# Router logits computed with the gate weights stationary, copied to SBUF and transposed back in a new step of the token pipeline

A Trainium2 kernel in raw Bass, reviewed for correctness before it was run.

## The reference

~~~python
import numpy as np
import jax
import jax.numpy as jnp
def _softmax(x, axis=-1):
    return jax.nn.softmax(x, axis=axis)
def _gelu(x):
    return jax.nn.gelu(x, approximate=True)
def _silu(x):
    return jax.nn.silu(x)
def _sigmoid(x):
    return jax.nn.sigmoid(x)
def _layernorm(x, axis=-1, eps=1e-05):
    m = jnp.mean(x, axis=axis, keepdims=True)
    v = jnp.var(x, axis=axis, keepdims=True)
    return (x - m) / jnp.sqrt(v + eps)
def _scatter_add(tgt, idx, src, axis=0):
    return tgt.at[idx].add(src)
def _segment_sum(src, seg, n):
    return jax.ops.segment_sum(src, seg, n)
kernel_name = 'mk_decoder_postln_d1_seqx_r4_ddd1af'
def setup_inputs(seed: int=0):
    np.random.seed(seed)
    _w = jnp.asarray
    def _rec_inputs():
        import jax
        import jax.numpy as jnp
        _rk = jax.random.key(seed)
        x = 7.22e-05 + 1 * jax.random.normal(jax.random.fold_in(_rk, 1), (2, 1024, 256), jnp.float32)
        _lenS = 1024 - jax.random.randint(jax.random.fold_in(_rk, 7), (2,), 0, max(1, 1024 // 4) + 1, jnp.int32)
        _lenS2 = 64 - jax.random.randint(jax.random.fold_in(_rk, 8), (2,), 0, max(1, 64 // 4) + 1, jnp.int32)
        _ctx_1024P = jax.random.normal(jax.random.fold_in(_rk, 11), (2, 16, 256), jnp.float32)
        _ctx_1024c = jax.random.dirichlet(jax.random.fold_in(_rk, 511), 0.3 * jnp.ones((16,), jnp.float32), (2, 64))
        _ctx_1024t = jnp.einsum('bsk,bkd->bsd', _ctx_1024c, _ctx_1024P)
        _ctx_1024t = _ctx_1024t * jax.lax.rsqrt(jnp.mean(jnp.square(_ctx_1024t)) + 1e-12) * 0.953939
        ctx_1024 = 4.13588e-05 + 0.999923 * (_ctx_1024t + 0.3 * jax.random.normal(jax.random.fold_in(_rk, 611), (2, 64, 256), jnp.float32))
        _validS = jnp.arange(1024)[None, :] < _lenS[:, None]
        _validS2 = jnp.arange(64)[None, :] < _lenS2[:, None]
        _causal = jnp.tril(jnp.ones((1024, 1024), dtype=bool))
        mask_Bx1xSxS2_bk1 = jnp.broadcast_to(_validS2[:, None, None, :], (2, 1, 1024, 64))
        return (x, ctx_1024, mask_Bx1xSxS2_bk1)
    x, ctx_1024, mask_Bx1xSxS2_bk1 = _rec_inputs()
    def _L0_attn_setup():
        import jax, jax.numpy as jnp
        import numpy as np
        import math
        D_MODEL = 256
        NUM_HEADS = 16
        D_HEAD = D_MODEL // NUM_HEADS
        BATCH = 4
        SEQ = 512
        def _trunc_normal(key, shape, sd):
            return sd * jax.random.truncated_normal(key, -3.0, 3.0, shape, dtype=jnp.float32)
        key = jax.random.key(seed)
        kx, kq, kk, kv, ko = jax.random.split(key, 5)
        sd = (2.0 / (NUM_HEADS * D_HEAD + D_MODEL)) ** 0.5
        x = jax.random.normal(kx, (BATCH, SEQ, D_MODEL), dtype=jnp.float32)
        WQ = _trunc_normal(kq, (NUM_HEADS, D_HEAD, D_MODEL), sd)
        WK = _trunc_normal(kk, (NUM_HEADS, D_HEAD, D_MODEL), sd)
        WV = _trunc_normal(kv, (NUM_HEADS, D_HEAD, D_MODEL), sd)
        WO = _trunc_normal(ko, (NUM_HEADS, D_MODEL, D_HEAD), sd)
        return {'x': x, 'WQ': WQ, 'WK': WK, 'WV': WV, 'WO': WO}
    _L0_attn_all = _L0_attn_setup()
    _L0_attn_in = {k: v for k, v in _L0_attn_all.items() if k in ('WQ', 'WK', 'WV', 'WO')}
    del _L0_attn_all
    def _L0_xattn_setup():
        import jax, jax.numpy as jnp
        import numpy as np
        B, S, D, H = (4, 512, 256, 16)
        HD = D // H
        key = jax.random.key(seed)
        ks = jax.random.split(key, 12)
        scale = 1.0 / np.sqrt(D)
        inp = {'queries': jax.random.normal(ks[0], (B, S, D), jnp.float32), 'keys': jax.random.normal(ks[1], (B, S, D), jnp.float32), 'values': jax.random.normal(ks[2], (B, S, D), jnp.float32), 'mask': jax.random.randint(ks[3], (B, 1, S, S), 0, 2).astype(bool), 'Wq': jax.random.normal(ks[4], (D, D), jnp.float32) * scale, 'bq': jnp.zeros((D,), jnp.float32), 'Wk': jax.random.normal(ks[5], (D, D), jnp.float32) * scale, 'bk': jnp.zeros((D,), jnp.float32), 'Wv': jax.random.normal(ks[6], (D, D), jnp.float32) * scale, 'bv': jnp.zeros((D,), jnp.float32), 'Wo': jax.random.normal(ks[7], (D, D), jnp.float32) * scale, 'bo': jnp.zeros((D,), jnp.float32)}
        return inp
    _L0_xattn_all = _L0_xattn_setup()
    _L0_xattn_in = {k: v for k, v in _L0_xattn_all.items() if k in ('Wq', 'bq', 'Wk', 'bk', 'Wv', 'bv', 'Wo', 'bo')}
    del _L0_xattn_all
    def _L0_ffn_setup():
        import jax, jax.numpy as jnp
        import numpy as np
        from jax import lax
        DIM = 256
        INTER = 128
        N_EXPERTS = 16
        TOPK = 4
        ROUTE_SCALE = 2.5
        VOCAB = 8000
        def _silu_and_mul(gu):
            gate, up = jnp.split(gu, 2, axis=-1)
            return jax.nn.silu(gate) * up
        key = jax.random.key(seed)
        ks = jax.random.split(key, 8)
        x = jax.random.normal(ks[0], (2, 128, DIM), dtype=jnp.float32)
        input_ids = jax.random.randint(ks[1], (2, 128), 0, VOCAB)
        s = 0.02
        gate_w = jax.random.normal(ks[2], (N_EXPERTS, DIM), dtype=jnp.float32) * s
        gate_b = jax.random.normal(ks[3], (N_EXPERTS,), dtype=jnp.float32) * s
        w13 = jax.random.normal(ks[4], (N_EXPERTS, 2 * INTER, DIM), dtype=jnp.float32) * s
        w2 = jax.random.normal(ks[5], (N_EXPERTS, DIM, INTER), dtype=jnp.float32) * s
        w13_s = jax.random.normal(ks[6], (2 * INTER, DIM), dtype=jnp.float32) * s
        w2_s = jax.random.normal(ks[7], (DIM, INTER), dtype=jnp.float32) * s
        return {'x': x, 'input_ids': input_ids, 'gate_w': gate_w, 'gate_b': gate_b, 'w13': w13, 'w2': w2, 'w13_s': w13_s, 'w2_s': w2_s}
    _L0_ffn_all = _L0_ffn_setup()
    _L0_ffn_in = {k: v for k, v in _L0_ffn_all.items() if k in ('input_ids', 'gate_w', 'gate_b', 'w13', 'w2', 'w13_s', 'w2_s')}
    del _L0_ffn_all
    return {'x': x, 'ctx_1024': ctx_1024, 'mask_Bx1xSxS2_bk1': mask_Bx1xSxS2_bk1, 'L0_attn_WQ': _L0_attn_in['WQ'], 'L0_attn_WK': _L0_attn_in['WK'], 'L0_attn_WV': _L0_attn_in['WV'], 'L0_attn_WO': _L0_attn_in['WO'], 'L0_xattn_Wq': _L0_xattn_in['Wq'], 'L0_xattn_bq': _L0_xattn_in['bq'], 'L0_xattn_Wk': _L0_xattn_in['Wk'], 'L0_xattn_bk': _L0_xattn_in['bk'], 'L0_xattn_Wv': _L0_xattn_in['Wv'], 'L0_xattn_bv': _L0_xattn_in['bv'], 'L0_xattn_Wo': _L0_xattn_in['Wo'], 'L0_xattn_bo': _L0_xattn_in['bo'], 'L0_ffn_input_ids': _L0_ffn_in['input_ids'], 'L0_ffn_gate_w': _L0_ffn_in['gate_w'], 'L0_ffn_gate_b': _L0_ffn_in['gate_b'], 'L0_ffn_w13': _L0_ffn_in['w13'], 'L0_ffn_w2': _L0_ffn_in['w2'], 'L0_ffn_w13_s': _L0_ffn_in['w13_s'], 'L0_ffn_w2_s': _L0_ffn_in['w2_s']}
def reference(x, ctx_1024, mask_Bx1xSxS2_bk1, L0_attn_WQ, L0_attn_WK, L0_attn_WV, L0_attn_WO, L0_xattn_Wq, L0_xattn_bq, L0_xattn_Wk, L0_xattn_bk, L0_xattn_Wv, L0_xattn_bv, L0_xattn_Wo, L0_xattn_bo, L0_ffn_input_ids, L0_ffn_gate_w, L0_ffn_gate_b, L0_ffn_w13, L0_ffn_w2, L0_ffn_w13_s, L0_ffn_w2_s):
    import jax
    import jax.numpy as jnp
    def _L0_attn_ref(x, WQ, WK, WV, WO):
        import jax, jax.numpy as jnp
        import numpy as np
        import math
        D_MODEL = 256
        NUM_HEADS = 16
        D_HEAD = D_MODEL // NUM_HEADS
        BATCH = 4
        SEQ = 512
        def _trunc_normal(key, shape, sd):
            return sd * jax.random.truncated_normal(key, -3.0, 3.0, shape, dtype=jnp.float32)
        Q = jnp.einsum('bsd,hkd->bhsk', x, WQ)
        K = jnp.einsum('bsd,hkd->bhsk', x, WK)
        V = jnp.einsum('bsd,hkd->bhsk', x, WV)
        d_k = Q.shape[-1]
        scores = jnp.einsum('bhqd,bhkd->bhqk', Q, K) / math.sqrt(d_k)
        seq_len = x.shape[-2]
        causal = jnp.tril(jnp.ones((seq_len, seq_len), dtype=bool))
        scores = jnp.where(causal, scores, -jnp.inf)
        probs = jax.nn.softmax(scores, axis=-1)
        attn = jnp.einsum('bhqk,bhkv->bhqv', probs, V)
        return jnp.einsum('bhsv,hdv->bsd', attn, WO)
    def _L0_xattn_ref(queries, keys, values, mask, Wq, bq, Wk, bk, Wv, bv, Wo, bo):
        import jax, jax.numpy as jnp
        import numpy as np
        B, S, D, H = (4, 512, 256, 16)
        HD = D // H
        b, sq, d = queries.shape
        def split_heads(x):
            return x.reshape(b, x.shape[1], H, HD).transpose(0, 2, 1, 3)
        q = split_heads(queries @ Wq + bq)
        k = split_heads(keys @ Wk + bk)
        v = split_heads(values @ Wv + bv)
        scores = jnp.einsum('bhqd,bhkd->bhqk', q, k) / jnp.sqrt(jnp.float32(HD))
        scores = jnp.where(mask, jnp.float32(-1000000000000000.0), scores)
        attn = jax.nn.softmax(scores, axis=-1)
        ctx = jnp.einsum('bhqk,bhkd->bhqd', attn, v)
        ctx = ctx.transpose(0, 2, 1, 3).reshape(b, sq, d)
        return ctx @ Wo + bo
    def _L0_ffn_ref(x, input_ids, gate_w, gate_b, w13, w2, w13_s, w2_s):
        import jax, jax.numpy as jnp
        import numpy as np
        from jax import lax
        DIM = 256
        INTER = 128
        N_EXPERTS = 16
        TOPK = 4
        ROUTE_SCALE = 2.5
        VOCAB = 8000
        def _silu_and_mul(gu):
            gate, up = jnp.split(gu, 2, axis=-1)
            return jax.nn.silu(gate) * up
        B, S, D = x.shape
        xt = x.reshape(-1, D)
        T = xt.shape[0]
        scores = jax.nn.sigmoid(xt.astype(jnp.float32) @ gate_w.T)
        biased = scores + gate_b
        _, idx = lax.top_k(biased, TOPK)
        w = jnp.take_along_axis(scores, idx, axis=-1)
        w = w / jnp.sum(w, axis=-1, keepdims=True)
        w = w * ROUTE_SCALE
        comb = jnp.zeros((T, N_EXPERTS), jnp.float32)
        comb = comb.at[jnp.arange(T)[:, None], idx].add(w)
        comb = comb.astype(x.dtype)
        def expert_body(y, args):
            w13_e, w2_e, c_e = args
            h = _silu_and_mul(xt @ w13_e.T)
            return (y + c_e[:, None] * (h @ w2_e.T), None)
        y, _ = lax.scan(expert_body, jnp.zeros_like(xt), (w13, w2, comb.T))
        y = y + _silu_and_mul(xt @ w13_s.T) @ w2_s.T
        return y.astype(x.dtype).reshape(B, S, D)
    x = _layernorm(x + _L0_attn_ref(x, L0_attn_WQ, L0_attn_WK, L0_attn_WV, L0_attn_WO), axis=-1)
    x = _layernorm(x + _L0_xattn_ref(x, ctx_1024, ctx_1024, mask_Bx1xSxS2_bk1, L0_xattn_Wq, L0_xattn_bq, L0_xattn_Wk, L0_xattn_bk, L0_xattn_Wv, L0_xattn_bv, L0_xattn_Wo, L0_xattn_bo), axis=-1)
    x = _layernorm(x + _L0_ffn_ref(x, L0_ffn_input_ids, L0_ffn_gate_w, L0_ffn_gate_b, L0_ffn_w13, L0_ffn_w2, L0_ffn_w13_s, L0_ffn_w2_s), axis=-1)
    return x
_drawn_inputs = setup_inputs
def setup_inputs(seed=0):
    import zlib
    import numpy as np
    out = dict(_drawn_inputs(seed))
    spreads = {'L0_xattn_bq': (0.0, 0.1),
     'L0_xattn_bk': (0.0, 0.8),
     'L0_xattn_bv': (0.0, 0.1),
     'L0_xattn_bo': (0.0, 0.1)}
    factors = {'L0_ffn_gate_w': 4.459,
     'L0_ffn_gate_b': 7.869,
     'L0_ffn_w13': 3.779,
     'L0_ffn_w2': 3.809,
     'L0_ffn_w13_s': 4.859,
     'L0_ffn_w2_s': 4.837}
    for name, (base, spread) in spreads.items():
        noise = np.random.default_rng([zlib.crc32(name.encode()), seed]).standard_normal(out[name].shape)
        drawn = base * np.exp(spread * noise) if base else spread * noise
        out[name] = jnp.asarray(drawn.astype(out[name].dtype))
    for name, factor in factors.items():
        out[name] = (out[name] * factor).astype(out[name].dtype)
    return out
~~~

## The kernel before

This version passed the check below.

Parts that the change does not touch are left out, as marked.

~~~python
from contextlib import ExitStack
import concourse.bass as bass
from concourse import mybir
F32 = mybir.dt.float32
F32R = mybir.dt.float32r
BF16 = mybir.dt.bfloat16
U8 = mybir.dt.uint8
I32 = mybir.dt.int32
U32 = mybir.dt.uint32
ALU = mybir.AluOpType
ACT = mybir.ActivationFunctionType
AX = mybir.AxisListType
P = 128
B, S, D, H, DH = 2, 1024, 256, 16, 16
KC = D // P
T = B * S
NT = T // P
TB = S // P
S2 = 64
E, TOPK, INTER = 16, 4, 128
XR = D + E + TOPK + 1
REGION = T + P
ROWS = E * REGION + (E - 1) * P
NBK = T * TOPK // P + E - 1
XB, XB4 = 8, 4
YB = 16
PASSES = ((0, 0), (0, 1), (1, 0))
ROUTE_SCALE = 2.5
EPS = 1e-5
SCALE = DH ** -0.5
NEG = -1e30
MASKED = -4e15
HG = 4
NG = B * H // HG
GB = H // HG
VW = DH + 1
HS = 32
SPLIT_Q = (0, 1, 2, 0, 1, 0)
SPLIT_K = (0, 0, 0, 1, 1, 2)
KR = len(SPLIT_Q) * DH
KM = KR + 3
CH = 512
NC = S // CH
GROUPS = (4, 4, 4, 4)
NGR = len(GROUPS)
FIRST = [sum(GROUPS[:q]) for q in range(NGR + 1)]
GMAX = max(GROUPS)
CHUNKS_OF = [[c for c in range(T // CH) if FIRST[q] < 4 * c + 4 <= FIRST[q + 1]] for q in range(NGR)]
GROUP_OF = [[q for q in range(NGR) if FIRST[q] < 4 * c + 4 and FIRST[q + 1] > 4 * c] for c in range(T // CH)]
PIECES = 3
EARLY = 3
NB1 = 32
assert -(-(FIRST[EARLY] * P * TOPK - E * (P - 1)) // P) >= NB1
A_JOBS = []
# ... lines 55 to 60 left out
NA = len(A_JOBS)
B_JOBS = [(c, j, pr) for c in range(NC) for j in range((c + 1) * CH // P) for pr in range(2)]
NB = len(B_JOBS)
A_SLOTS = 17
A_BANKS = (1, 7, 0)
NEXT_A = {17: (0,), 18: (1,), 20: (2,), 21: (3, 4), 22: (5,), 23: (6, 7)}
A_HEAD = sum(len(v) for v in NEXT_A.values())
NV = NB // 2
C0 = CH // P
DIAG = [n for n, (c, j, _) in enumerate(B_JOBS) if P * j >= CH * c]
ND = len(DIAG)
R_SLOT = 14
# ... lines 73 to 92 left out
        if n % 2 and n >= 3:
            out.append(("V", (n - 3) // 2))
        if n == 2 * C0 + 1:
            out.append(("O", 0))
    return out
def vector_order(g):
    out = step_order(g)
    if ("M", 0) not in out:
        return out
    m = out.index(("M", 0))
    early = [s for s in out[:m] if s[0] == "A2"]
    return [s for s in out[:m] if s[0] != "A2"] + [out[m]] + early + out[m + 1:]
LAGS = {"S": 0, "T": 2, "V": 4, "N": 4, "P": 5, "O": 5, "Y": 6, "Z": 7, "X": 8, "L": 9, "R": 9, "M": 10, "Q": 10,
        "W": 11, "K": 12, "I": 12}
SHARED_STEPS = (("G", 3, 0), ("G", 4, 1), ("G", 5, 2), ("G", 5, 3), ("E", 5, 0), ("D", 6, 0), ("E", 6, 1), ("A", 6, 0),
                ("D", 7, 1), ("A", 7, 1), ("B", 7, 0), ("G", 8, 4), ("G", 8, 5), ("G", 9, 6), ("G", 9, 7), ("E", 10, 2),
                ("D", 10, 2), ("U", 11, 0), ("E", 11, 3), ("A", 11, 2))
def x_order():
    out, waiting = [], []
    ends = {2 * FIRST[q + 1] - 1: q for q in range(NGR)}
    for step in range(2 * NT + LAGS["I"]):
        for kind, lag in LAGS.items():
            n = step - lag
            if kind in "STV":
                if 0 <= n < 2 * NT:
# ... lines 118 to 125 left out
        if step - LAGS["I"] in ends:
            q = ends[step - LAGS["I"]]
            waiting += [(q, t, k) for t in range(FIRST[q], FIRST[q + 1]) for k in range(TOPK)]
        for kind, after, c in SHARED_STEPS:
            if step == 2 * NT - 1 + after:
# ... lines 131 to 139 left out
def build(nc, a, out, qk_parts, l_dram, slots, sums_of, marks):
    with ExitStack() as ctx:
        def sb(name, shape, dt):
            return ctx.enter_context(nc.sbuf_tensor(name, shape, dt))
        def sem(name):
            return ctx.enter_context(nc.semaphore(name))
        def wait(eng, s, value):
            if not isinstance(value, int) or value > 0:
                eng.wait_ge(s, value)
# ... lines 149 to 184 left out
        ox = ct[:, 2048:2560].rearrange("p (u d) -> p u d", u=2)
        oTx = ct[:, 2560:3072].rearrange("p (u o s) -> p u o s", u=2, o=2)
        pTx = ct[:, 3072:4096].rearrange("p (u r s) -> p u r s", u=2, r=4)
        sg = ct[:, 0:1024].rearrange("p (u s) -> p u s", u=2)
        hT = ct[:, 1024:2048].rearrange("p (u s) -> p u s", u=2)
        gsil = ct[:, 0:384].rearrange("p (u s) -> p u s", u=3)
        hblk = ct[:, 384:768].rearrange("p (u s) -> p u s", u=3)
        yb = xT[:].rearrange("p c t -> p (c t)")[:, 0:YB * D].rearrange("p (u d) -> p u d", u=YB)
        wqkv_mem = sb("w_qkv", [P, KC * 3 * D], F32)
        wqkv = wqkv_mem[:, :].rearrange("p (c n) -> p c n", c=KC)
        bv = wqkv_mem[:, 0:D]
        bo = wqkv_mem[:, D:2 * D]
        marked = wqkv_mem[:, 0:(NBK + 1) * (E + 1)]
        late = on_mem[:, 0:240]
        st3 = late[:, 0:96].rearrange("p (t n) -> p t n", t=NT)
        mv3 = late[:, 96:128].rearrange("p (t n) -> p t n", t=NT)
        ve3, rstd3, nmr3 = (late[:, 128 + 16 * i:144 + 16 * i] for i in range(3))
        root = late[:, 176:240].rearrange("p (i t) -> p i t", t=NT)
        ohb = marked.rearrange("p (b e) -> p b e", e=E + 1)
        mask_words = wqkv_mem[:, 2 * D:2 * D + NT * S2 // 4].bitcast(mybir.dt.uint32)
        mask8 = mask_words.bitcast(U8).rearrange("p (t k) -> p t k", t=NT)
        mask = wqkv_mem[:, 3 * D:3 * D + NT * S2 // 2].bitcast(BF16).rearrange("p (t k) -> p t k", t=NT)
        w_mem = sb("w_o1_xqkv", [P, 2048], F32)
        wo1 = w_mem[:, 0:512].rearrange("p (c n) -> p c n", c=GB // 2)
        wxq, wxk, wxv = (w_mem[:, 512 * i:512 * i + 512].rearrange("p (c n) -> p c n", c=KC) for i in (1, 2, 3))
# ... lines 210 to 298 left out
        ps = ctx.enter_context(nc.psum_tensor("ps", [P, 8, CH], F32))
# ... lines 300 to 345 left out
        V_BANKS = (6, 7, 6, 7, 6, 2, 3, 4)
        QK = [(b, o, t) for b in range(B) for o in range(2) for t in range(2)]
        NQK, NVJ = len(QK), NT // 2
# ... lines 349 to 364 left out
        XO = x_order()
        BLOCKS = block_steps()
        routed = []
        PADS_AT, LATE_AT, TURN_AT, ADD_AT = 10, 27, 16, 38
# ... lines 369 to 372 left out
        KV_TILES = (5, 15)
        LN3_BASE = 2 * NT
        ADDS = ((0, 4), (4, 2), (6, 2), (8, 4), (12, 2), (14, 2))
        FINAL8 = NB1 + E
        FINAL12 = (FIRST[3] * P * TOPK + E * (P - 1)) // P
        LINES_AT = {60: 0, 64: 1, 72: 2, 76: 3}
        LINE_ADD = 60
# ... lines 380 to 382 left out
        STATS_END = [3 * LN3_BASE + sum(2 * n + 1 for _, n in ADDS[:c + 1]) for c in range(len(ADDS))]
        W_TILE, W_LAG = 4, 4
        W_ACT, W_POOL = NT - W_TILE, NT - W_TILE - W_LAG
        SHARED = E
# ... lines 387 to 556 left out
        def _(pool):
            nc.gpsimd.memset(ks[KR:P], 1.0).then_inc(filled, 1)
            pool.wait_ge(filled, 1)
            for r in range(2):
                sums = DH * (1 - r)
                nc.gpsimd.memset(v_pairs[:, :, r, :, sums:sums + DH], 0.0).then_inc(filled, 1)
            pool.wait_ge(filled, 3)
            for r in range(2):
                sums = DH * (1 - r)
                nc.gpsimd.memset(v_pairs[:, :, r, :, sums:sums + 1], 1.0).then_inc(filled, 1)
            nc.gpsimd.memset(nmx[:], 3e38).then_inc(filled, 1)
            nc.gpsimd.memset(half[:], -0.5).then_inc(filled, 1)
            for n in range(NQK):
                pool.wait_ge(part_b, n + 1)
                nc.gpsimd.tensor_tensor(parts[:, n % 2, 2, :], rest[:, n % 2, :], parts[:, n % 2, 1, :],
                                        ALU.subtract).then_inc(part_c, 1)
                g = n - 4
                if 0 <= g < 3:
                    pool.wait_ge(v_kept, NVJ // B)
                    nc.gpsimd.tensor_copy(vg[:, g], v_all[:, 0:TB, HG * g:HG * g + HG, :]).then_inc(vg_ready, 1)
            pool.wait_ge(stored[0], 16 * 4)
            pool.wait_ge(stored[1], 16 * 4)
            pool.wait_ge(part_c, NQK)
            nc.gpsimd.memset(rl, 0.0).then_inc(filled, 1)
            pool.wait_ge(filled, 8)
            zero = nc.gpsimd.to_reg(0.0)
            def cut(g, n):
                pool.wait_ge(b_exp, g * NB + n + 1)
                diag = pt[:, n % 4, :, 0:P]
                nc.gpsimd.affine_select(diag, diag, [[0, 2], [1, P]], ALU.is_ge, zero, base=0,
                                        channel_multiplier=-1).then_inc(b_cut, 1)
            def normalise(g):
                pool.wait_ge(l_spread[g % 2], 64 * (g // 2 + 1))
                nc.gpsimd.tensor_tensor(on[:, g, :], on[:, g, :], rl[:, g % 2, :], ALU.mult).then_inc(o_scaled, 1)
                if g % 2:
                    pool.wait_ge(o_scaled, g + 1)
                    nc.gpsimd.tensor_tensor(on[:, g, :], on[:, g, :], on[:, g - 1, :], ALU.add).then_inc(o_done, 1)
            for g in range(NG):
                for n in DIAG[:2 * C0]:
                    cut(g, n)
                if 1 <= g < NG - 2:
                    n = g + 2
                    pool.wait_ge(pv_done, NV * g)
                    pool.wait_ge(v_kept, NVJ)
                    nc.gpsimd.tensor_copy(vg[:, n % 3], v_all[:, n // GB * TB:n // GB * TB + TB,
                                                             n % GB * HG:n % GB * HG + HG, :]).then_inc(vg_ready, 1)
# ... lines 603 to 606 left out
            normalise(NG - 2)
            pool.wait_ge(vg_ready, NG)
            pool.wait_ge(pv_done, NV * NG)
            nc.gpsimd.memset(vbd, 0.0).then_inc(filled, 1)
            for d in range(2):
                pool.wait_ge(filled, 9 + d)
                nc.gpsimd.memset(vbd[S2 * d:S2 * d + S2, :, :, VW * d + DH:VW * d + VW], 1.0).then_inc(filled, 1)
            def power(n):
                pool.wait_ge(ln_chain, 3 * n + 3)
                nc.gpsimd.tensor_tensor(rstd[:, n % 4:n % 4 + 1], ve[:, n % 4:n % 4 + 1], half[:],
                                        ALU.pow).then_inc(ln_pow, 1)
            def w_low(e):
                pool.wait_ge(w_hi, 2 * e + 2)
                for raw, high, low in zip(raw_of(e), part_of(e, 0), part_of(e, 1)):
                    nc.gpsimd.tensor_tensor(low, raw, high, ALU.subtract).then_inc(w_lo, 1)
            def x_low(c):
                pool.wait_ge(xs_hi, c + 1)
                pool.wait_ge(r_logit, GROUP_OF[c][-1] + 1)
                nc.gpsimd.tensor_tensor(xs_l[:, :, CH * c:CH * c + CH], xT[:, :, CH * c:CH * c + CH],
                                        xs_h[:, :, CH * c:CH * c + CH], ALU.subtract).then_inc(xs_lo, 1)
            for t in range(NT):
                power(t)
                if t >= W_TILE + W_LAG:
                    w_low(t - W_TILE - W_LAG)
            pool.wait_ge(xq_ready, 8)
            nc.gpsimd.memset(biased, -3e38).then_inc(filled, 1)
            pool.wait_ge(ld_late, 16 * 16)
            for kind, n in XO:
                if kind == "S" and n < NT:
                    pool.wait_ge(xT_kept, n + 1)
                    nc.gpsimd.tensor_tensor(x[:, n, :], x[:, n, :], bo, ALU.add).then_inc(bo_added, 1)
                if kind == "S" and n % 2 and W_POOL + n // 2 <= E:
# ... lines 639 to 645 left out
                if kind == "C":
                    q, t, k = n
                    if (t, k) == (FIRST[q], 0):
                        pool.wait_ge(r_index, q + 1)
                        pool.wait_ge(r_comb, q + 1)
                        pool.wait_ge(ln_done, NT + FIRST[q + 1])
                    pool.indirect_dma_start(
                        slots, bass.IndirectOffsetOnAxis(ridx[:, t, k:k + 1].bitcast(U32), 0),
                        xe[:, t, :], None).then_inc(scattered[q], 16)
            for b in range(NBK):
                u, kept = kept_by(b)
                pool.wait_ge(yb_kept[u], kept)
                pool.indirect_dma_start(sums_of, bass.IndirectOffsetOnAxis(idxs[:, b:b + 1].bitcast(U32), 0),
                                        yb[:, b % YB, :], None).then_inc(landed[b % YB], 16)
        @block.scalar
        def _(act):
            def part_a_of(n):
# ... lines 663 to 665 left out
                src = ps[:, 2 + 2 * (n % 2):4 + 2 * (n % 2), :].rearrange("p a b -> p (a b)")
                nc.scalar.activation(parts[:, n % 2, 0, :], src, ACT.Copy).then_inc(part_a, 1)
            for n in range(NQK):
                part_a_of(n)
                act.wait_ge(resid, n + 1)
                nc.scalar.activation(parts[:, n % 2, 1, :], rest[:, n % 2, :], ACT.Copy).then_inc(part_b, 1)
            act.wait_ge(m_T, 1)
            nc.scalar.activation(mrow[:], ps[0:3 * HG * TB, 0, 0:64].bitcast(BF16), ACT.Copy).then_inc(m_row, 1)
            act.wait_ge(stored[0], 16 * 4)
            act.wait_ge(stored[1], 16 * 4)
            act.wait_ge(part_c, NQK)
            def group(g, order):
                for kind, n in order:
                    if kind == "B":
                        c, j, pr = B_JOBS[n]
                        w = CH * (c + 1) - max(CH * c, P * j)
                        act.wait_ge(b_ready, g * NB + n + 1)
                        wait(act, pv_done, g * NV + ((n - 4) // 2 + 1))
                        nc.scalar.activation(pt[:, n % 4, :, 0:w], ps[:, 2 + 2 * (n % 2):4 + 2 * (n % 2), 0:w],
                                             ACT.Exp, scale=SCALE).then_inc(b_exp, 1)
                    if kind in ("O", "Op"):
                        act.wait_ge(pv_done, g * NV + (C0 if kind == "O" else 0))
                        gi = g if kind == "O" else g - 1
                        nc.scalar.activation(on[:, gi, CH * n:CH * n + CH], ps[:, 6, :], ACT.Copy).then_inc(o_kept, 1)
                    if kind == "M":
                        act.wait_ge(m_T, g + 2)
                        wait(act, m_loaded, g * 48 + 48)
                        nc.scalar.activation(mrow[:], ps[0:3 * HG * TB, 0, 0:64].bitcast(BF16),
                                             ACT.Copy).then_inc(m_row, 1)
            for g in range(NG):
                group(g, step_order(g))
            act.wait_ge(pv_done, NG * NV)
            nc.scalar.activation(on[:, NG - 1, CH:S], ps[:, 6, :], ACT.Copy).then_inc(o_kept, 1)
            act.wait_ge(ld_late, 16 * 16)
            act.wait_ge(b_ready, NB * NG)
            def w_high(e):
                act.wait_ge(ld_ws if e == SHARED else ld_we[e // 4], 32)
                for raw, high in zip(raw_of(e), part_of(e, 0)):
                    nc.scalar.activation(high, raw, ACT.Copy).then_inc(w_hi, 1)
            for t in range(NT + 1):
                if W_TILE <= t < NT:
                    w_high(t - W_TILE)
                if t < NT:
                    act.wait_ge(xT_ready, t + 1)
                    nc.scalar.activation(xT[:, :, P * t:P * t + P],
                                         ps[:, 2 + t % 2, 0:D].rearrange("p (c s) -> p c s", c=KC),
                                         ACT.Copy).then_inc(xT_kept, 1)
                if t and t % 4 == 0:
                    for o in range(2):
# ... lines 715 to 718 left out
            def shared(c):
                act.wait_ge(g_ready, c + 1)
                wait(act, h_done, c - 1)
                nc.scalar.activation(sg[:, c % 2, :], ps[:, c % 2, :], ACT.Silu).then_inc(g_silu, 1)
                act.wait_ge(h_done, c + 1)
                wait(act, moe_y, c - 1)
                if c == 0:
                    act.wait_ge(xo_ready, 2 * NT)
                if c == 1:
                    act.wait_ge(y_ready, 2 * NT)
                nc.scalar.activation(hs[c % 2][:, 0], hT[:, c % 2, :], ACT.Copy).then_inc(h_hi, 1)
            def x_high(c):
                act.wait_ge(xT_kept, NT + 4 * c + 4)
                act.wait_ge(xs_ready, 2 * (4 * c + 4))
                nc.scalar.activation(xs_h[:, :, CH * c:CH * c + CH], xT[:, :, CH * c:CH * c + CH],
                                     ACT.Copy).then_inc(xs_hi, 1)
            def move_y(c):
                act.wait_ge(moe_y, c + 1)
                for u in range(2):
                    nc.scalar.activation(kept_y[c - 2][:, 2 * u:2 * u + 2].rearrange("p t d -> p (t d)"),
                                         ps[:, c % 2 + 2 * u, :], ACT.Copy).then_inc(y_moved, 1)
            for kind, n in XO:
                if kind == "S":
# ... lines 742 to 747 left out
                if kind == "T":
# ... lines 749 to 751 left out
                    nc.scalar.activation(pTx[:, n % 2].rearrange("p r s -> p (r s)"), ps[:, 2 + n % 2, :],
                                         ACT.Copy).then_inc(xpT_kept, 1)
                if kind == "O":
                    act.wait_ge(xoT_ready, n + 1)
                    if n >= 2:
                        act.wait_ge(y_ready, NT + n - 1)
                    nc.scalar.activation(oTx[:, n % 2].rearrange("p o s -> p (o s)"), ps[:, 5, 0:D],
                                         ACT.Copy).then_inc(xo_kept, 1)
                if kind == "Z":
                    act.wait_ge(ln_shift, n + 1)
                    nc.scalar.activation(x[:, n, :], x[:, n, :], ACT.Identity, bias=nmr[:, n % 4:n % 4 + 1],
                                         scale=rstd[:, n % 4:n % 4 + 1]).then_inc(ln_done, 1)
                if kind == "X":
                    act.wait_ge(xT_ready, NT + n + 1)
                    nc.scalar.activation(xT[:, :, P * n:P * n + P],
                                         ps[:, 7, 0:D].rearrange("p (c s) -> p c s", c=KC),
                                         ACT.Copy).then_inc(xT_kept, 1)
                if kind == "L":
                    act.wait_ge(r_logit, n + 1)
                    size = GROUPS[n]
                    nc.scalar.activation(score[:, FIRST[n]:FIRST[n + 1], :],
                                         ps[:, 7, D:D + size * E].rearrange("p (t e) -> p t e", t=size),
                                         ACT.Exp, scale=-1.0).then_inc(r_kept, 1)
                    for c in CHUNKS_OF[n]:
                        x_high(c)
                if kind == "E":
                    shared(n)
                if kind == "A" and n >= 2:
                    move_y(n)
            move_y(3)
            for kind, b in BLOCKS:
                if kind == "T":
# ... lines 784 to 788 left out
                    nc.scalar.activation(xsp[b % 3][:, 0].rearrange("p k s -> p (k s)"), ps[:, b % 2, 0:D],
                                         ACT.Copy).then_inc(xb_hi, 1)
                if kind == "U":
                    act.wait_ge(gu_ready, b + 1)
# ... lines 793 to 797 left out
                if kind == "H":
# ... lines 799 to 801 left out
                    else:
                        act.wait_ge(moe_y, 4)
                    nc.scalar.activation(hsp[:, b % 3, 0], ps[:, 4 + b % 2, 0:P], ACT.Copy).then_inc(hb_hi, 1)
                if kind == "D" and kept_by(b)[0] == 0:
                    act.wait_ge(yb_ready, b + 1)
# ... lines 807 to 820 left out
        def _(dve):
# ... lines 822 to 825 left out
            def group(g, order):
                for kind, n in order:
                    if kind in ("A", "A2"):
# ... lines 829 to 831 left out
                        if n == 0:
                            wait(dve, m_chain, ga * 4)
                        nc.vector.tensor_reduce(nmx[:, c, h0:h0 + nh, i],
                                                ps[:, A_BANKS[n % 3], 0:w * nh].rearrange("p (h k) -> p h k", h=nh),
                                                axis=AX.X, op=ALU.max, negate=True).then_inc(a_max, 1)
                    if kind == "R":
                        recip(g - 1, (g - 1) % 3)
                    if kind == "M":
# ... lines 840 to 843 left out
                        dve.wait_ge(m_chain, base + 1)
                        wait(dve, m_T, g + 1)
                        nc.vector.tensor_copy(mparts[:, 0, :], nm[:, 0, :]).then_inc(m_chain, 1)
                        dve.wait_ge(m_chain, base + 2)
# ... lines 848 to 890 left out
            def norm_stats(n, src, t, slot):
                if not isinstance(n, int) or n >= 4:
                    dve.wait_ge(ln_done, n - 3)
                nc.vector.tensor_tensor(x[:, t, :], src, x[:, t, :], ALU.add).then_inc(ln_in, 1)
                dve.wait_ge(ln_in, n + 1)
                nc.vector.bn_stats(st[:, slot, :], x[:, t, :]).then_inc(ln_chain, 1)
                dve.wait_ge(ln_chain, n * 3 + 1)
# ... lines 898 to 928 left out
            def link(instruction, n=1):
                instruction.then_inc(r_chain, 1)
                steps[0] += n
                dve.wait_ge(r_chain, steps[0])
            def norm_shift(n, slot):
                dve.wait_ge(ln_pow, n + 1)
                nc.vector.scalar_tensor_tensor(nmr[:, slot:slot + 1], mv[:, slot, 0:1], -1.0, rstd[:, slot:slot + 1],
                                               ALU.mult, ALU.mult).then_inc(ln_shift, 1)
            def route_scores(q):
                tiles = slice(FIRST[q], FIRST[q + 1])
                if q == 0:
                    dve.wait_ge(filled, 12)
                dve.wait_ge(r_kept, q + 1)
                link(nc.vector.tensor_scalar(score[:, tiles], score[:, tiles], 1.0, None, ALU.add))
                link(nc.vector.reciprocal(score[:, tiles], score[:, tiles]))
                link(nc.vector.tensor_tensor(biased[:, tiles, 0:E], score[:, tiles],
                                             gb[:].unsqueeze(1).to_broadcast([P, GROUPS[q], E]), ALU.add))
            def route_pick(q):
                tiles = slice(FIRST[q], FIRST[q + 1])
                end = FIRST[q + 1] - 1
                for t in range(FIRST[q], end):
                    nc.vector.max(top8[:, t, :], biased[:, t, 0:E]).then_inc(r_chain, 1)
                link(nc.vector.max(top8[:, end, :], biased[:, end, 0:E]), GROUPS[q])
                link(nc.vector.memset(top8[:, tiles, TOPK:8], -3e38))
                for t in range(FIRST[q], end):
# ... lines 954 to 979 left out
            def slot_rows(q):
# ... lines 981 to 985 left out
                for i in range(size - 1):
                    nc.vector.max(rtop[:, FIRST[q] + i, :], vrow[:, i, :]).then_inc(r_chain, 1)
                link(nc.vector.max(rtop[:, end, :], vrow[:, size - 1, :]), size)
                if q >= 1:
# ... lines 990 to 995 left out
            ROUND = float(3 * 2 ** 22)
            def blocks_in(out_, counts, shift):
# ... lines 998 to 1000 left out
                link(nc.vector.tensor_scalar(out_, scratch[:, 0:n], -ROUND, None, ALU.add))
            def run_sums(n, shifts, at):
                for i, s in enumerate(shifts):
                    src, dst = running[(at + i) % 2], running[(at + i + 1) % 2]
# ... lines 1005 to 1041 left out
            def late_table(part):
                n = 3 * E
                ends = running[0][:, 2 * E:2 * E + n]
                if part == 0:
                    dve.wait_ge(r_index, NGR)
                    blocks_in(bounds2[:, E:4 * E], totals, P / 2 - 0.5)
                if part == 1:
# ... lines 1049 to 1074 left out
                    experts_of(n + 1)
                if part == 8:
                    rows_of(n + 1)
                if part == 9:
                    dve.wait_ge(r_turned, 1)
                    table_of()
                    nc.vector.memset(ended[:, 0:1], 1.0).then_inc(r_table, 1)
            def keep_table(blocks, turned):
                nc.vector.tensor_copy(tabrow[:, blocks], turned[:, blocks]).then_inc(tab_in, 1)
            def x_low(c):
                dve.wait_ge(xs_hi, c + 1)
                dve.wait_ge(xs_lo, c)
                dve.wait_ge(r_logit, GROUP_OF[c][-1] + 1)
                nc.vector.tensor_tensor(xs_l[:, :, CH * c:CH * c + CH], xT[:, :, CH * c:CH * c + CH],
                                        xs_h[:, :, CH * c:CH * c + CH], ALU.subtract).then_inc(xs_lo, 1)
            def shared(c):
                dve.wait_ge(g_silu, c + 1)
                wait(dve, h_hi, c - 1)
                wait(dve, h_lo, c - 1)
                nc.vector.tensor_tensor(hT[:, c % 2, :], ps[:, 2 + c % 2, :], sg[:, c % 2, :],
                                        ALU.mult).then_inc(h_done, 1)
                dve.wait_ge(h_hi, c + 1)
                wait(dve, moe_y, c - 1)
                nc.vector.tensor_tensor(hs[c % 2][:, 1], hT[:, c % 2, :], hs[c % 2][:, 0],
                                        ALU.subtract).then_inc(h_lo, 1)
            def add_shared(c):
                dve.wait_ge(moe_y, c + 1)
                for q in GROUP_OF[c]:
                    dve.wait_ge(scattered[q], 16 * TOPK * GROUPS[q])
                for i in range(4):
                    t = 4 * c + i
                    nc.vector.tensor_tensor(x[:, t, :], y_of(c, i), x[:, t, :], ALU.add).then_inc(y_added, 1)
            for kind, n in XO:
                if kind == "S":
                    s3 = ps[:, n % 2, :].rearrange("p (h k) -> p h k", h=8)
                    dve.wait_ge(xs_ready, n + 1)
                    nc.vector.tensor_reduce(mxx[:, n % 2, :], s3, axis=AX.X, op=ALU.max).then_inc(xs_max, 1)
                    dve.wait_ge(xs_max, n + 1)
                    if n >= 2:
# ... lines 1114 to 1155 left out
            def add_kept(t):
                q = max(q for q in range(NGR) if FIRST[q] <= t)
                dve.wait_ge(scattered[q], 16 * TOPK * GROUPS[q])
                dve.wait_ge(y_moved, (t - 8) // 2 + 1)
                nc.vector.tensor_tensor(x[:, t, :], kept_y[t // 4 - 2][:, t % 4, :], x[:, t, :], ALU.add).then_inc(y_added, 1)
            added = [0]
            def add_line(i):
                u, k = i // TOPK, i % TOPK
                dve.wait_ge(ld_line[u], 16)
                dve.wait_ge(y_added, 2 * u + 2)
                wait(dve, acc_in, added[0])
                nc.vector.tensor_tensor(x[:, 2 * u:2 * u + 2], x[:, 2 * u:2 * u + 2], lineb[u][:, k], ALU.add)\
                  .then_inc(acc_in, 1)
# ... lines 1169 to 1280 left out
        def _(pe):
# ... lines 1282 to 1396 left out
            for t in range(NT + 4):
                if t < NT:
                    if t >= 2:
                        pe.wait_ge(ln_in, t - 1)
                    pe.wait_ge(o_done, (t // TB + 1) * GB // 2)
                    for q in range(GB // 2):
# ... lines 1403 to 1407 left out
                if 0 <= s < NT:
                    pe.wait_ge(ln_done, s + 1)
                    if s >= 2:
                        pe.wait_ge(xT_kept, s - 1)
                    transpose_x(s, 2 + s % 2)
                s -= 1
                if s >= 0 and s % 4 == 3:
                    pe.wait_ge(xT_kept, s + 1)
                    for o in range(2):
                        if s >= 4:
# ... lines 1418 to 1448 left out
            def ranks(q):
# ... lines 1450 to 1467 left out
                                     start=False, stop=False)
                last = nc.tensor.matmul(rank, ones, slot_base[:, 0:size * E].rearrange("p (t e) -> p t e", t=size),
                                        start=False, stop=True)
                if q >= 1:
                    last = nc.tensor.matmul(ps[:, 5, D + GMAX * E:D + (GMAX + 1) * E], ones, msum[:, q], start=True,
                                            stop=True)
                last.then_inc(r_rank, 1)
            pe.wait_ge(ln_in, NT)
            pe.wait_ge(xT_kept, NT)
            pe.wait_ge(kv_kept, 20)
            pe.wait_ge(xq_kept, 8)
            pe.wait_ge(mask_ready, 1)
            tiles, logits = 0, 0
            for kind, n in XO:
                if kind == "S":
                    t, o = n // 2, n % 2
                    if n >= 2:
                        pe.wait_ge(xs_sub, n - 1)
                    nc.tensor.matmul(ps[:, n % 2, :], q2[:, o, P * t:P * t + P],
                                     kbd[:, o, t // TB].rearrange("p h k -> p (h k)"), start=True, stop=False)
                    nc.tensor.matmul(ps[:, n % 2, :], identb[:], mask[:, t, :].unsqueeze(1).to_broadcast([P, 8, S2]),
                                     start=False, stop=True).then_inc(xs_ready, 1)
                if kind == "T":
                    pe.wait_ge(xp_exp, n + 1)
                    if n >= 2:
# ... lines 1493 to 1507 left out
                if kind == "P":
                    pe.wait_ge(xo_norm, n + 1)
                    if n >= 1:
                        pe.wait_ge(xo_kept, n)
                    oT_turned[0] = n + 1
                    wait(pe, r_index, ranked[0])
                    for o in range(2):
                        last = nc.tensor.transpose(ps[:, 5, P * o:P * o + P], ox[:, n % 2, P * o:P * o + P], identf[:])
                    last.then_inc(xoT_ready, 1)
                if kind == "Y":
                    pe.wait_ge(xo_kept, n + 1)
                    if n >= 1:
                        pe.wait_ge(ln_in, NT + n)
                    for o in range(2):
                        last = nc.tensor.matmul(ps[:, 6, 0:D], oTx[:, n % 2, o, :], wxo[:, o, :],
                                                start=(o == 0), stop=(o == 1))
                    last.then_inc(y_ready, 1)
                if kind == "X":
                    pe.wait_ge(ln_done, NT + n + 1)
                    if n >= 1:
                        pe.wait_ge(xT_kept, NT + n)
                        wait(pe, r_kept, logits)
                    tiles = n + 1
                    transpose_x(n, 7)
                if kind == "L":
                    pe.wait_ge(xT_kept, NT + FIRST[n + 1])
                    pe.wait_ge(xT_kept, NT + tiles)
                    logits = n + 1
                    for t in range(FIRST[n], FIRST[n + 1]):
                        at = D + E * (t - FIRST[n])
                        for k in range(KC):
                            last = nc.tensor.matmul(ps[:, 7, at:at + E], xT[:, k, P * t:P * t + P],
                                                    gw[:, k, :], start=(k == 0), stop=(k == KC - 1))
                    last.then_inc(r_logit, 1)
                if kind == "G":
                    project(n // 2, n % 2)
                if kind == "U":
                    pe.wait_ge(r_table, 1)
                    pe.wait_ge(xo_kept, oT_turned[0])
                    pe.wait_ge(r_index, ranked[0])
                    nc.tensor.transpose(ps[0:2, 5, 0:P], tabF, identf[:]).then_inc(r_turned, 1)
                if kind == "D":
                    down(n)
                if kind == "K":
                    ranks(n)
# ... lines 1553 to 1555 left out
            for kind, b in BLOCKS:
# ... lines 1557 to 1590 left out
                if kind == "H":
# ... lines 1592 to 1595 left out
                        pe.wait_ge(xo_norm, NT)
                    else:
                        pe.wait_ge(r_index, NGR)
                    nc.tensor.transpose(ps[:, 4 + b % 2, 0:P], hblk[:, b % 3, :], identf[:]).then_inc(hb_T, 1)
                if kind == "D":
                    pe.wait_ge(hb_lo, b + 1)
                    if b >= 2:
                        pe.wait_ge(yb_kept[kept_by(b - 2)[0]], kept_by(b - 2)[1])
                    elif b == 0:
                        pe.wait_ge(ln_in, 2 * NT)
                    else:
                        pe.wait_ge(xT_kept, 2 * NT)
                        pe.wait_ge(r_kept, NGR)
                    for n, (hp, wp) in enumerate(PASSES):
                        last = nc.tensor.matmul(ps[:, 6 + b % 2, 0:D], hsp[:, b % 3, hp, :],
                                                w2s[:, bass.ds(expert[b], 1), wp, :],
                                                start=(n == 0), stop=(n == 2))
                    last.then_inc(yb_ready, 1)
            pe.wait_ge(xb_lo, NBK)
            pe.wait_ge(hb_done, NBK)
            pe.wait_ge(hb_lo, NBK)
            for b in (NBK - 2, NBK - 1):
                pe.wait_ge(yb_kept[kept_by(b)[0]], kept_by(b)[1])
            for c, (t, n) in enumerate(ADDS):
                if c == 0:
# ... lines 1621 to 1631 left out
def kernel(**inputs):
# ... lines 1633 to 1679 left out
    for name, v in data.items():
        v = np.ascontiguousarray(v)
        arrays["in_" + name] = v
        aps[name] = nc.dram_tensor("in_" + name, v.shape, mybir.dt.from_np(v.dtype), kind="ExternalInput").ap()
    out = nc.dram_tensor("out_tokens", (P, NT, D), F32, kind="ExternalOutput").ap()
    qk_parts = nc.dram_tensor("qk_parts", (2, B, 2, 3, P, S), BF16, kind="Internal").ap()
    l_dram = nc.dram_tensor("row_sums", (2, NG, HG, S), F32, kind="Internal").ap()
    slots = nc.dram_tensor("expert_slots", (ROWS, XR), F32, kind="Internal").ap()
    sums_of = nc.dram_tensor("expert_outputs", (TOPK * T + (2 * E - 1) * P, D), F32, kind="Internal").ap()
    marks = nc.dram_tensor("block_marks", (NBK + 1, E + 1), F32, kind="Internal").ap()
# ... lines 1690 to 1694 left out
~~~

## The change

The router product used each 128-token tile of `xT` as the stationary operand and streamed only 16 gate columns past it. The new version keeps `gw` stationary and streams 256 tokens per matmul, so a group of four tiles needs four matmuls into banks 6 and 7. The scalar engine copies the `[E, 256]` halves to SBUF. A new step `J`, one pipeline step later, transposes them back to token-major logits in bank 7 for the exponential. `r_logit` and `r_kept` now count two events per group, and the waits on them are rescaled.

~~~diff
--- before.py
+++ after.py
@@ -101,9 +101,9 @@
         return out
     m = out.index(("M", 0))
     early = [s for s in out[:m] if s[0] == "A2"]
     return [s for s in out[:m] if s[0] != "A2"] + [out[m]] + early + out[m + 1:]
-LAGS = {"S": 0, "T": 2, "V": 4, "N": 4, "P": 5, "O": 5, "Y": 6, "Z": 7, "X": 8, "L": 9, "R": 9, "M": 10, "Q": 10,
+LAGS = {"S": 0, "J": 10, "T": 2, "V": 4, "N": 4, "P": 5, "O": 5, "Y": 6, "Z": 7, "X": 8, "L": 9, "R": 10, "M": 10, "Q": 10,
         "W": 11, "K": 12, "I": 12}
 SHARED_STEPS = (("G", 3, 0), ("G", 4, 1), ("G", 5, 2), ("G", 5, 3), ("E", 5, 0), ("D", 6, 0), ("E", 6, 1), ("A", 6, 0),
                 ("D", 7, 1), ("A", 7, 1), ("B", 7, 0), ("G", 8, 4), ("G", 8, 5), ("G", 9, 6), ("G", 9, 7), ("E", 10, 2),
                 ("D", 10, 2), ("U", 11, 0), ("E", 11, 3), ("A", 11, 2))
@@ -193,8 +193,9 @@
         wqkv_mem = sb("w_qkv", [P, KC * 3 * D], F32)
         wqkv = wqkv_mem[:, :].rearrange("p (c n) -> p c n", c=KC)
         bv = wqkv_mem[:, 0:D]
         bo = wqkv_mem[:, D:2 * D]
+        turned_logits = (vg_flat[0:E, 2816:3072], wqkv_mem[0:E, 1280:1536])
         marked = wqkv_mem[:, 0:(NBK + 1) * (E + 1)]
         late = on_mem[:, 0:240]
         st3 = late[:, 0:96].rearrange("p (t n) -> p t n", t=NT)
         mv3 = late[:, 96:128].rearrange("p (t n) -> p t n", t=NT)
@@ -620,9 +621,9 @@
                 for raw, high, low in zip(raw_of(e), part_of(e, 0), part_of(e, 1)):
                     nc.gpsimd.tensor_tensor(low, raw, high, ALU.subtract).then_inc(w_lo, 1)
             def x_low(c):
                 pool.wait_ge(xs_hi, c + 1)
-                pool.wait_ge(r_logit, GROUP_OF[c][-1] + 1)
+                pool.wait_ge(r_logit, 2 * GROUP_OF[c][-1] + 1)
                 nc.gpsimd.tensor_tensor(xs_l[:, :, CH * c:CH * c + CH], xT[:, :, CH * c:CH * c + CH],
                                         xs_h[:, :, CH * c:CH * c + CH], ALU.subtract).then_inc(xs_lo, 1)
             for t in range(NT):
                 power(t)
@@ -766,9 +767,13 @@
                     nc.scalar.activation(xT[:, :, P * n:P * n + P],
                                          ps[:, 7, 0:D].rearrange("p (c s) -> p c s", c=KC),
                                          ACT.Copy).then_inc(xT_kept, 1)
                 if kind == "L":
-                    act.wait_ge(r_logit, n + 1)
+                    act.wait_ge(r_logit, 2 * n + 1)
+                    nc.scalar.activation(turned_logits[0], ps[0:E, 6, D:2 * D], ACT.Copy)
+                    nc.scalar.activation(turned_logits[1], ps[0:E, 7, D:2 * D], ACT.Copy).then_inc(r_kept, 1)
+                if kind == "J":
+                    act.wait_ge(r_logit, 2 * n + 2)
                     size = GROUPS[n]
                     nc.scalar.activation(score[:, FIRST[n]:FIRST[n + 1], :],
                                          ps[:, 7, D:D + size * E].rearrange("p (t e) -> p t e", t=size),
                                          ACT.Exp, scale=-1.0).then_inc(r_kept, 1)
@@ -937,9 +942,9 @@
             def route_scores(q):
                 tiles = slice(FIRST[q], FIRST[q + 1])
                 if q == 0:
                     dve.wait_ge(filled, 12)
-                dve.wait_ge(r_kept, q + 1)
+                dve.wait_ge(r_kept, 2 * q + 2)
                 link(nc.vector.tensor_scalar(score[:, tiles], score[:, tiles], 1.0, None, ALU.add))
                 link(nc.vector.reciprocal(score[:, tiles], score[:, tiles]))
                 link(nc.vector.tensor_tensor(biased[:, tiles, 0:E], score[:, tiles],
                                              gb[:].unsqueeze(1).to_broadcast([P, GROUPS[q], E]), ALU.add))
@@ -1083,9 +1088,9 @@
                 nc.vector.tensor_copy(tabrow[:, blocks], turned[:, blocks]).then_inc(tab_in, 1)
             def x_low(c):
                 dve.wait_ge(xs_hi, c + 1)
                 dve.wait_ge(xs_lo, c)
-                dve.wait_ge(r_logit, GROUP_OF[c][-1] + 1)
+                dve.wait_ge(r_logit, 2 * GROUP_OF[c][-1] + 1)
                 nc.vector.tensor_tensor(xs_l[:, :, CH * c:CH * c + CH], xT[:, :, CH * c:CH * c + CH],
                                         xs_h[:, :, CH * c:CH * c + CH], ALU.subtract).then_inc(xs_lo, 1)
             def shared(c):
                 dve.wait_ge(g_silu, c + 1)
@@ -1476,9 +1481,9 @@
             pe.wait_ge(xT_kept, NT)
             pe.wait_ge(kv_kept, 20)
             pe.wait_ge(xq_kept, 8)
             pe.wait_ge(mask_ready, 1)
-            tiles, logits = 0, 0
+            tiles, logits, turned, sums = 0, 0, 0, 0
             for kind, n in XO:
                 if kind == "S":
                     t, o = n // 2, n % 2
                     if n >= 2:
@@ -1517,28 +1522,40 @@
                 if kind == "Y":
                     pe.wait_ge(xo_kept, n + 1)
                     if n >= 1:
                         pe.wait_ge(ln_in, NT + n)
+                    wait(pe, r_kept, 2 * logits - 1)
+                    sums = n + 1
                     for o in range(2):
                         last = nc.tensor.matmul(ps[:, 6, 0:D], oTx[:, n % 2, o, :], wxo[:, o, :],
                                                 start=(o == 0), stop=(o == 1))
                     last.then_inc(y_ready, 1)
                 if kind == "X":
                     pe.wait_ge(ln_done, NT + n + 1)
                     if n >= 1:
                         pe.wait_ge(xT_kept, NT + n)
-                        wait(pe, r_kept, logits)
+                        wait(pe, r_kept, max(2 * logits - 1, 2 * turned))
                     tiles = n + 1
                     transpose_x(n, 7)
                 if kind == "L":
                     pe.wait_ge(xT_kept, NT + FIRST[n + 1])
                     pe.wait_ge(xT_kept, NT + tiles)
                     logits = n + 1
-                    for t in range(FIRST[n], FIRST[n + 1]):
-                        at = D + E * (t - FIRST[n])
+                    pe.wait_ge(ln_in, NT + sums)
+                    wait(pe, r_kept, 2 * turned)
+                    for half_at in range(2):
+                        t = FIRST[n] + 2 * half_at
                         for k in range(KC):
-                            last = nc.tensor.matmul(ps[:, 7, at:at + E], xT[:, k, P * t:P * t + P],
-                                                    gw[:, k, :], start=(k == 0), stop=(k == KC - 1))
+                            last = nc.tensor.matmul(ps[0:E, 6 + half_at, D:2 * D], gw[:, k, :],
+                                                    xT[:, k, P * t:P * t + 2 * P], start=(k == 0), stop=(k == KC - 1))
+                    last.then_inc(r_logit, 1)
+                if kind == "J":
+                    turned = n + 1
+                    pe.wait_ge(r_kept, 2 * n + 1)
+                    pe.wait_ge(xT_kept, NT + tiles)
+                    for i in range(GROUPS[n]):
+                        last = nc.tensor.transpose(ps[:, 7, D + E * i:D + E * i + E],
+                                                   turned_logits[i // 2][:, P * (i % 2):P * (i % 2) + P], identf[0:E, 0:E])
                     last.then_inc(r_logit, 1)
                 if kind == "G":
                     project(n // 2, n % 2)
                 if kind == "U":
@@ -1604,9 +1621,9 @@
                     elif b == 0:
                         pe.wait_ge(ln_in, 2 * NT)
                     else:
                         pe.wait_ge(xT_kept, 2 * NT)
-                        pe.wait_ge(r_kept, NGR)
+                        pe.wait_ge(r_kept, 2 * NGR)
                     for n, (hp, wp) in enumerate(PASSES):
                         last = nc.tensor.matmul(ps[:, 6 + b % 2, 0:D], hsp[:, b % 3, hp, :],
                                                 w2s[:, bass.ds(expert[b], 1), wp, :],
                                                 start=(n == 0), stop=(n == 2))
~~~

## The check

The check is the build for the chip, then a run in the instruction-level simulator with its race detector on. The run must end, and the outputs must be finite and agree with the reference within bounds. The ways it can end:

A. it passes
B. a data race: two accesses to the same memory (SBUF, PSUM or DRAM) that nothing orders, a PSUM bank conflict among them
C. a semaphore race: a wait that different increments can meet, or an increment or clear that is not ordered with a wait and can change what the wait sees
D. deadlock or hang: instructions wait on each other for ever, whether the build finds the cycle, the simulator stops, or the run times out
E. NaN or inf turns up in an output or on the way
F. wrong values: finite, but they differ from the reference by more than the check allows
G. a read of memory that was never written or still holds another tile's data, or an access out of bounds
H. the build refuses the kernel: no space, an operand or instruction that the hardware rules do not allow, or a check of the builder such as low-precision accumulation
I. the chip stops the program with an error

## The review, before the run

**Shapes and layout.** `gw[:, k, :]` against 256 columns of `xT` gives `[16, 256]`, which fits `ps[0:E, 6 + half_at, D:2 * D]`. Each transpose takes `[16, 128]` with `identf[0:E, 0:E]` and yields `[128, 16]` at `D + E * i`. The index `turned_logits[i // 2]` with column `P * (i % 2)` restores tile order. Safe.

**Bank 6.** Y writes columns 0:D and DVE reads them. L waits `pe.wait_ge(ln_in, NT + sums)`, so DVE has finished. The next Y waits `r_kept >= 2 * logits - 1`. Block D(0) follows J(3), which has waited for `r_kept` 7. Safe.

**Bank 7.** L waits for `xT_kept` and for `2 * turned`. J waits for `2 * n + 1`. X waits for the larger of the two counts. Each accumulation group opens and closes without another group between its matmuls. Safe.

**Counts.** `r_kept` goes L(0)=1, J(0)=2, up to J(3)=8. `route_scores` waits for `2 * q + 2`, and R moved to lag 10, after J. `r_logit` follows the same pattern, and both `x_low` versions wait for the L event. Safe.

**Scratch.** `turned_logits[1]` starts at column 1280, where `mask` ends. It overlaps `marked` (80 * 17 = 1360 columns) in 1280:1360. That is safe if the last blocks of `marked` are written only after group 3 is routed, which the elided code must ensure. The `vg_flat` tail cannot be checked here. A rewrite of `turned_logits` by L(q) waits for `r_logit` 2q+1, after J(q-1).

**First ACT copy.** The copy to `turned_logits[0]` carries no increment; the next copy's increment stands for both. ScalarE is strict FIFO, so this is probably accepted. It is still unlike the visible ACT code, where every activation increments something.

**Step classification.** `J` must reach the per-group branch of `x_order`, which is elided. If it fell into a per-tile branch, `GROUPS[n]` would fail at n = 4.

**Order of J against the shared expert: least trust.** The ACT block was split in the middle. After the Exp, the unchanged lines `for c in CHUNKS_OF[n]: x_high(c)` now sit under `if kind == "J"`. So `xs_hi` for a chunk comes only after `act.wait_ge(r_logit, 2 * n + 2)`, that is, after PE's J(n).

With NT = 16, `ends` holds 7, 15, 23 and 31:

- L(3) has lag 9 and falls at step 40.
- J(3) has lag 10 and falls at step 41.
- `("G", 9, 6)` and `("G", 9, 7)` fall at step 31 + 9 = 40, appended after that step's LAGS kinds.

PE therefore runs L(3), `project(3, 0)`, `project(3, 1)`, and only then J(3).

`project(3, ...)` multiplies the split tokens of chunk 3, which is tiles 12 to 15. `CHUNKS_OF[3]` is `[3]`, so `x_high(3)` belongs to group 3. The projection's body is elided, but it must wait for `xs_hi` or `xs_lo` to reach 4, and `x_low(3)` itself waits for `xs_hi` 4. The cycle is:

- PE at G(6) waits for chunk 3's split.
- The split waits for ACT's `x_high(3)`, which sits behind `r_logit >= 8`.
- `r_logit` 8 is incremented by PE's J(3), which is behind G(6) in PE's queue.

L(3) brings `r_logit` only to 7. Before the change `x_high(3)` followed L(3), which preceded G(6) in PE order, so the tight schedule worked. Chunk 2 is safe: J(2) is at step 33 and G(4) at step 39. Chunks 0 and 1 have more room. `SHARED_STEPS` was not moved with the new step.

**Numerics.** The same products are followed by an fp32 copy and a transpose through the identity. No concern.

Chances: A 6%, B 10%, C 1%, D 74%, E 1%, F 2%, G 2%, H 4%, I 0%.

Forecast: D

## The result

The version deadlocked.

~~~text
DeadlockException: Deadlock detected!
simulate(): machine quiescent with 21 timeline(s) still parked — deadlock:
  core 0 I-10631: parked on DeviceAcquire { device: Engine { engine: PE, component: WAIT_STAGE }, role: OTHER, parts: DeviceParts { mask: 65535, mode: 0 } }
  core 0 I-10631: parked on SemWait { wait: SyncWait { sync_type: semaphore, id: 194, ant_name: Some("xs_lo"), wait_mode: sem_ge_imm, wait_value: Some(4), wait_reg: None }, receive_overhead_ns: 29 }
  core 0 I-10632: parked on DeviceAcquire { device: Engine { engine: PE, component: WAIT_STAGE }, role: OTHER, parts: DeviceParts { mask: 65535, mode: 0 } }
  core 0 I-10633: parked on DeviceAcquire { device: Engine { engine: PE, component: WAIT_STAGE }, role: OTHER, parts: DeviceParts { mask: 65535, mode: 0 } }
  core 0 I-10634: parked on DeviceAcquire { device: Engine { engine: PE, component: WAIT_STAGE }, role: OTHER, parts: DeviceParts { mask: 65535, mode: 0 } }
  core 0 I-10635: parked on DeviceAcquire { device: Engine { engine: PE, component: WAIT_STAGE }, role: OTHER, parts: DeviceParts { mask: 65535, mode: 0 } }
  core 0 I-10636: parked on DeviceAcquire { device: Engine { engine: PE, component: WAIT_STAGE }, role: OTHER, parts: DeviceParts { mask: 65535, mode: 0 } }
  core 0 I-10639: parked on DeviceAcquire { device: Engine { engine: PE, component: WAIT_STAGE }, role: OTHER, parts: DeviceParts { mask: 65535, mode: 0 } }
  core 0 I-1961: parked on SemWait { wait: SyncWait { sync_type: semaphore, id: 178, ant_name: Some("r_index"), wait_mode: sem_ge_imm, wait_value: Some(4), wait_reg: None }, receive_overhead_ns: 8 }
  core 0 I-3433: parked on SemWait { wait: SyncWait { sync_type: semaphore, id: 174, ant_name: Some("r_logit"), wait_mode: sem_ge_imm, wait_value: Some(8), wait_reg: None }, receive_overhead_ns: 8 }
  core 0 I-3435: parked on DeviceAcquire { device: Engine { engine: Activation, component: WAIT_STAGE }, role: OTHER, parts: DeviceParts { mask: 65535, mode: 0 } }
  core 0 I-378: parked on SemWait { wait: SyncWait { sync_type: semaphore, id: 187, ant_name: Some("tab_in"), wait_mode: sem_ge_imm, wait_value: Some(1), wait_reg: None }, receive_overhead_ns: 0 }
  core 0 I-6049: parked on SemWait { wait: SyncWait { sync_type: semaphore, id: 172, ant_name: Some("r_kept"), wait_mode: sem_ge_imm, wait_value: Some(8), wait_reg: None }, receive_overhead_ns: 7 }
  core 0 I-6051: parked on DeviceAcquire { device: Engine { engine: DVE, component: WAIT_STAGE }, role: OTHER, parts: DeviceParts { mask: 65535, mode: 0 } }
[cut]
~~~

## The repair

A later version passed the same check. Against the failing version:

~~~diff
--- before.py
+++ after.py
@@ -99,19 +99,19 @@
     out = step_order(g)
     if ("M", 0) not in out:
         return out
     m = out.index(("M", 0))
     early = [s for s in out[:m] if s[0] == "A2"]
     return [s for s in out[:m] if s[0] != "A2"] + [out[m]] + early + out[m + 1:]
 LAGS = {"S": 0, "J": 10, "T": 2, "V": 4, "N": 4, "P": 5, "O": 5, "Y": 6, "Z": 7, "X": 8, "L": 9, "R": 10, "M": 10, "Q": 10,
         "W": 11, "K": 12, "I": 12}
 SHARED_STEPS = (("G", 3, 0), ("G", 4, 1), ("G", 5, 2), ("G", 5, 3), ("E", 5, 0), ("D", 6, 0), ("E", 6, 1), ("A", 6, 0),
-                ("D", 7, 1), ("A", 7, 1), ("B", 7, 0), ("G", 8, 4), ("G", 8, 5), ("G", 9, 6), ("G", 9, 7), ("E", 10, 2),
+                ("D", 7, 1), ("A", 7, 1), ("B", 7, 0), ("G", 8, 4), ("G", 8, 5), ("G", 10, 6), ("G", 10, 7), ("E", 10, 2),
                 ("D", 10, 2), ("U", 11, 0), ("E", 11, 3), ("A", 11, 2))
 def x_order():
     out, waiting = [], []
     ends = {2 * FIRST[q + 1] - 1: q for q in range(NGR)}
     for step in range(2 * NT + LAGS["I"]):
         for kind, lag in LAGS.items():
             n = step - lag
             if kind in "STV":
                 if 0 <= n < 2 * NT:
~~~

## Why

**Fault.** The change split the scalar engine's old `L` branch in two. The lines `for c in CHUNKS_OF[n]:` and `x_high(c)` stayed after the Exp, so they now belong to `if kind == "J":`, behind `act.wait_ge(r_logit, 2 * n + 2)`. The steps of the shared expert, which need that split of the tokens, kept their places in `SHARED_STEPS`.

**Places.** With NT = 16 the last group ends at n = 31. By the lags, L(3) falls at step 31 + 9 = 40 and J(3) at 31 + 10 = 41. `("G", 9, 6)` and `("G", 9, 7)` fall at 2 * NT - 1 + 9 = 40, and shared steps are added after that step's `LAGS` kinds. The queues then hold, in code order:

- PE: L(3), G(6), G(7), J(3).
- ACT: the two copies of L(3); then, in J(3), the wait on `r_logit` 8, the Exp and `x_high(3)`.

**Cycle.**

1. PE's L(3) brings `r_logit` to 7. G(6) calls `project(3, 0)`, for chunk 3, and PE stops on `xs_lo` >= 4, the first semaphore wait the tool reports for PE.
2. Every `x_low(3)` waits for `xs_hi` >= 4, and that fourth increment is ACT's `x_high(3)`.
3. ACT is parked ahead of it, on `r_logit` >= 8.
4. The eighth increment is the `last.then_inc(r_logit, 1)` of PE's J(3), which stands behind G(6) and G(7) in PE's own queue.

DVE is held by the same knot. The wait for `r_kept` >= 8, listed next to a DVE instruction, matches `dve.wait_ge(r_kept, 2 * q + 2)` at q = 3, and the eighth increment is ACT's Exp in J(3). The waits on `r_index` 4 and `tab_in` 1 fit consumers further downstream.

Before the change, `x_high(3)` stood behind the wait for L(3), which PE issued before G(6), so the tight schedule ran.

**Repair.** Two numbers change: `("G", 10, 6), ("G", 10, 7)`. Both steps move to step 41, where J(3) is emitted first because `LAGS` kinds precede shared steps. PE issues J(3), `r_logit` reaches 8, and ACT passes to the Exp and `x_high(3)`. The low half follows and G(6) can start. J(3) itself waits for `r_kept` 7 and for `xT_kept`. The first comes from ACT's copies in L(3), which depend on PE's L(3), and neither needs G(6). This cures the order and removes no wait. The repair has no other change. The scratch buffers, the copy without an increment and the rescaled counts are all kept by the passing version.

**Not settled.** The elided code does not show whether Pool or DVE makes `xs_lo` 4. If DVE does, and its `x_low(3)` stands behind `route_scores(3)`, then the wait on `r_kept` 8 is a second path of the cycle. In that case moving `x_high` back under `L` alone would not be enough (not run). The repair covers both paths.

## On a chip

It would very probably hang on a chip too, because the cycle is in the program order and semaphore counts of the code; no run on a chip is shown. The Trainium skill's page on debugging hangs lists an unsatisfiable set of semaphore waits as a cause of hangs, and its TensorE page says that matmuls stay in program order, with only weight loads pulled ahead, so J(3)'s transposes could not overtake the waiting G(6).

## The review in hindsight

The review was right in both cause and letter. The deciding step was to notice that the unchanged lines `for c in CHUNKS_OF[n]: x_high(c)` "now sit under `if kind == "J"`", and then to put numbers on the schedule: L(3) at step 40, G(6) and G(7) at the end of step 40, J(3) at step 41. "`SHARED_STEPS` was not moved with the new step" is the very place that the repair edits. The body of `project` was elided, and the guess that it waits for `xs_hi` or `xs_lo` to reach 4 was confirmed by the tool as `xs_lo` 4.

One point was narrow. Under counts it passed "R moved to lag 10, after J" as safe, without following what else that wait on DVE could hold back. The Exp that DVE's `route_scores(3)` waits for had moved from L(3) to J(3), so that wait too now depended on PE's J(3), and the tool shows a wait on `r_kept` 8 beside a parked DVE instruction. Whether that wait also holds back chunk 3's low half is not shown, so the forecast loses nothing by it.

## What to carry to other kernels

When one step of a software pipeline is split in two, list every statement of the old step and ask which half it now follows, unchanged lines included. A line that lands in the later half can delay its consumers. Then recompute the step numbers of those consumers in every engine's queue, the last group included, where the slack was smallest here. Matching semaphore counts do not suffice: the increment must also stand ahead, in its own engine's order, of anything that needs what it releases.
